# A change to a kernel

A Trainium2 kernel in Tile for eight cores. Each change is traced through the code before it is run; then its result is given, and at the end why.

## The inputs

From the reference program:

~~~python
kernel_name = 'mk_seq_postln_d1_jaxref_r8_38e36b'
~~~

The reference program's inputs, by name, type and shape, before any split over the cores:

~~~text
L0_attn_x: bfloat16 [32, 256, 128]
L0_attn_in_proj_w: bfloat16 [512, 128]
L0_attn_in_proj_b: bfloat16 [512]
L0_attn_conv_w: bfloat16 [256, 1, 4]
L0_attn_conv_b: bfloat16 [256]
L0_attn_A_log: bfloat16 [256, 16]
L0_attn_B_param: bfloat16 [256, 16]
L0_attn_C_param: bfloat16 [256, 16]
L0_attn_log_dt: bfloat16 [256]
L0_attn_out_proj_w: bfloat16 [128, 256]
L0_attn_out_proj_b: bfloat16 [128]
L0_ffn_shared_w1: bfloat16 [256, 128]
L0_ffn_shared_w2: bfloat16 [128, 256]
L0_ffn_expert_w1: bfloat16 [8, 256, 128]
L0_ffn_expert_w2: bfloat16 [8, 128, 256]
L0_ffn_router_w: bfloat16 [8, 128]
L0_ffn_ln_gamma: bfloat16 [128]
L0_ffn_ln_beta: bfloat16 [128]
~~~

## The kernel

This version passes the check below. Lines that stand in the diff are not repeated here, as marked.

~~~python
import concourse.bass as bass
from concourse import mybir
from concourse.masks import make_identity
BF = mybir.dt.bfloat16
F32 = mybir.dt.float32
ALU = mybir.AluOpType
ACTF = mybir.ActivationFunctionType
AX = mybir.AxisListType.X
PSUM = bass.MemoryType.PSUM
SHARD = ("core_a", "core_b", "hbm")
EPS = 1e-5
def input_shard_spec():
    return {
        "L0_attn_x": (SHARD, None, None),
        "L0_attn_A_log": (SHARD, None),
        "L0_attn_B_param": (SHARD, None),
        "L0_attn_C_param": (SHARD, None),
        "L0_attn_log_dt": (SHARD,),
        "L0_ffn_expert_w1": (SHARD, None, None),
        "L0_ffn_expert_w2": (SHARD, None, None),
    }
def kernel(tc, ins, outs):
    nc = tc.nc
    with (
        tc.sbuf_pool(name="cst", bufs=1) as cp,
        tc.sbuf_pool(name="wk", bufs=2) as wk,
        tc.tile_pool(name="psz", bufs=4, space=PSUM) as psz,
        tc.tile_pool(name="psa", bufs=2, space=PSUM) as psa,
        tc.tile_pool(name="psm", bufs=2, space=PSUM) as psm,
        nc.allow_non_contiguous_dma(reason="small parameter vectors, toeplitz reads"),
    ):
        _body(tc, nc, ins, outs[0], cp, wk, psz, psa, psm)
def _body(tc, nc, ins, out, cp, wk, psz, psa, psm):
    A = {k.replace("L0_attn_", "").replace("L0_ffn_", ""): v for k, v in ins.items()}
    kscr = nc.dram_tensor("kscr", [32, 320], BF)
    def sb(shape, dt, name):
        return cp.tile(shape, dt, name=name)
    EWall = sb([128, 8, 4, 128], BF, "EWall")
    U = [sb([128, 1024], BF, f"U{c}") for c in range(2)]
    Yr = [sb([128, 4, 256], BF, f"Yr{i}") for i in range(2)]
    OUTg = [sb([128, 8, 2, 128], BF, f"OUTg{b}") for b in range(4)]
    kpar = sb([4, 4, 128], BF, "kpar")
    ldt = sb([4, 8], BF, "ldt")
    xs = sb([128, 4, 2, 128], BF, "xs")
    wx = sb([128, 2, 2, 128], BF, "wx")
    cw = sb([128, 2, 4], BF, "cw")
    cb = sb([128, 2], BF, "cb")
    ib = sb([128, 2], BF, "ib")
    ibr = sb([1, 256], BF, "ibr")
    gb = sb([128, 2], BF, "gb")
    wq = sb([128, 2, 4, 128], BF, "wq")
    opw = sb([128, 256], BF, "opw")
    rw = sb([8, 128], BF, "rw")
    bo = sb([128, 128], BF, "bo")
    ipw = A["in_proj_w"]
    warm = sb([128, 512], BF, "warm")
    ident = sb([128, 128], BF, "ident")
    tau = sb([128, 256], F32, "tau")
    xT = sb([128, 4, 259], BF, "xT")
    ones1 = sb([1, 1], BF, "ones1")
    kmask = sb([128, 4, 32], BF, "kmask")
    kpad = sb([32, 320], BF, "kpad")
# ... lines 63 to 68 stand in the diff
                          in_=A["x"].rearrange("b (p t) d -> p b (t d)", t=2))
        nc.scalar.dma_start(out=ldt[:], in_=A["log_dt"].rearrange("(g c) -> g c", g=4))
        make_identity(nc, ident[:])
        nc.sync.dma_start(out=kpar[:, 0, :], in_=A["A_log"].rearrange("(g c) n -> g (c n)", g=4))
        nc.scalar.dma_start(out=cw[:].rearrange("p c t -> p (c t)"),
# ... lines 74 to 228 stand in the diff
                w2 = A[n2]
                if o == 0:
                    w1 = w1.rearrange("e f d -> (e f) d")
                    w2 = w2.rearrange("e f d -> (e f) d")
                nc.sync.dma_start(out=wq[:, o, 0:2, :], in_=w1.rearrange("(h p) d -> p h d", h=2))
# ... lines 234 to 239 stand in the diff
                    nc.tensor.matmul(pwm[:], warm[:, 0:128], warm[:], start=True, stop=True)
            warmup(5)
            nc.vector.tensor_copy(kpar[:, 3, :].rearrange("g (c n) -> g c n", n=16),
                                  ldt[:].unsqueeze(2).broadcast_to([4, 8, 16]))
            kp2 = psm.tile([128, 4, 4], BF, name="kp2", tag="m")
            for i in (0, 3):
                nc.tensor.transpose(kp2[:, i, :], kpar[:, i, :], ident[0:4, 0:4])
            rate = sb([128, 4], F32, "rate")
            edt = sb([128, 4], F32, "edt")
            wgt = sb([128, 4], F32, "wgt")
            kps = sb([128, 4, 4], F32, "kps")
            nc.vector.tensor_copy(kps[:, 0::3, :], kp2[:, 0::3, :])
            nc.vector.tensor_tensor(rate[:], kps[:, 0, :], kps[:, 3, :], ALU.add)
            nc.scalar.activation(edt[:], kps[:, 3, :], ACTF.Exp)
            nc.scalar.activation(rate[:], rate[:], ACTF.Exp)
            kE = sb([128, 4, 256], BF, "kE")
            for g in range(4):
                nc.scalar.activation(kE[:, g, :], tau[:], ACTF.Exp, scale=rate[:, g:g + 1])
            WT = sb([128, 2, 4, 128], BF, "WT")
            W2T = sb([128, 8, 4, 8], BF, "W2T")
            def wtap(ct):
                pw = psm.tile([128, 4, 128], F32, name="pw", tag="m")
                nc.tensor.matmul(pw[:], wx[:, 0, ct, :], diag[:, ct], start=True, stop=True)
                if ct == 0:
                    nc.vector.tensor_copy(WT[:, ct], pw[:])
                else:
                    nc.scalar.copy(WT[:, ct], pw[:])
            for bp in range(2):
                px = psz.tile([128, 2, 2, 128], BF, name="px", tag="z")
                for b in range(2):
                    for tt in range(2):
                        nc.tensor.transpose(px[:, b, tt, :], xs[:, 2 * bp + b, tt, :], ident[:])
                nc.vector.tensor_copy(xT[:, 2 * bp:2 * bp + 2, 3:259].rearrange("k b (p t) -> k b p t", t=2),
                                      px[:].rearrange("k b t p -> k b p t"))
            klhs = sb([128, 4, 32], BF, "klhs")
            kp3 = psm.tile([128, 2, 4], BF, name="kp3", tag="m")
# ... lines 276 to 284 stand in the diff
            pc = sb([128, 2, 3], F32, "pc")
            cws = sb([128, 2], F32, "cws")
            nc.vector.tensor_tensor(cwf[:], cw[:], ib[:].unsqueeze(2).broadcast_to([128, 2, 4]), ALU.mult)
            nc.vector.tensor_copy(pc[:, :, 2:3], cwf[:, :, 0:1])
            nc.vector.tensor_reduce(cws[:], cwf[:], AX, ALU.add)
            nc.vector.tensor_tensor(pc[:, :, 1:2], pc[:, :, 2:3], cwf[:, :, 1:2], ALU.add)
            nc.vector.tensor_tensor(bu[:], cws[:], cb[:], ALU.add)
            nc.vector.tensor_tensor(pc[:, :, 0:1], pc[:, :, 1:2], cwf[:, :, 2:3], ALU.add)
            sc = sb([128, 2, 3], F32, "sc")
            hs = sb([128, 2, 3], F32, "hs")
            nhs = sb([128, 2, 3], F32, "nhs")
            EW = sb([128, 2, 4, 128], BF, "EW")
            qa = [sb([128, 4, 128], BF, f"qa{o}") for o in range(2)]
            qb = [sb([128, 4, 128], BF, f"qb{o}") for o in range(2)]
            def quant1(o):
                nc.vector.tensor_reduce(sc[:, o, 0:2], wq[:, o, 0:2, :], AX, ALU.add, apply_absolute_value=True)
                nc.vector.tensor_reduce(sc[:, o, 2:3], wq[:, o, 2:4, :].rearrange("p h d -> p (h d)"), AX, ALU.add,
                                        apply_absolute_value=True)
            def quant2(o):
                nc.vector.tensor_scalar(sc[:, o, 0:2], sc[:, o, 0:2], 1.0 / 128, EPS, ALU.mult, ALU.max)
                nc.vector.tensor_scalar(sc[:, o, 2:3], sc[:, o, 2:3], 1.0 / 256, EPS, ALU.mult, ALU.max)
                nc.vector.tensor_scalar(hs[:, o], sc[:, o], 0.5, None, ALU.mult)
                nc.vector.tensor_scalar(nhs[:, o], sc[:, o], -0.5, None, ALU.mult)
            def quant3(o, j):
                lo, hi = ((0, 1), (1, 2), (2, 4))[j]
                nc.vector.tensor_scalar(qa[o][:, lo:hi, :], wq[:, o, lo:hi, :], hs[:, o, j:j + 1], sc[:, o, j:j + 1],
                                        ALU.is_gt, ALU.mult)
                nc.vector.tensor_scalar(qb[o][:, lo:hi, :], wq[:, o, lo:hi, :], nhs[:, o, j:j + 1], sc[:, o, j:j + 1],
                                        ALU.is_lt, ALU.mult)
            def quant4(o):
                nc.vector.tensor_tensor(qa[o][:], qa[o][:], qb[o][:], ALU.subtract)
            def quant_t(o):
                pe = psm.tile([128, 4, 128], BF, name="pe", tag="m")
                for j in range(4):
                    nc.tensor.transpose(pe[:, j, :], qa[o][:, j, :], ident[:])
                nc.vector.tensor_copy(EW[:, o], pe[:])
            u = [sb([128, 4, 256], BF, f"u{c}") for c in range(2)]
            T = [sb([128, 8, 256], BF, f"T{q}") for q in range(2)]
            def loadT(eng, q, h):
                eng.dma_start(out=T[q][64 * h:64 * h + 64], in_=bass.AP(kscr[:, :].tensor, 1 + (16 * h + 8 * q) * 320,
                                                                        [[1, 64], [320, 8], [1, 256]]))
            def upart(ct, bp):
                pu = psz.tile([128, 2, 256], F32, name="pu", tag="z")
                for k in range(4):
                    nc.tensor.matmul(pu[:], WT[:, ct, k, :], xT[:, bp * 2:bp * 2 + 2, k:k + 256], start=(k == 0),
                                     stop=(k == 3))
                nc.vector.tensor_tensor(pu[:, :, 0:3], pu[:, :, 0:3], pc[:, ct, :].unsqueeze(1).broadcast_to([128, 2, 3]),
                                        ALU.subtract)
                nc.scalar.activation(u[ct][:, bp * 2:bp * 2 + 2, ::-1], pu[:], ACTF.Silu, bias=bu[:, ct:ct + 1])
            def usend(ct):
                return cc.remote_dma_broadcast_einops(
                    U[ct][:], u[ct][:].rearrange("p b t -> p (b t)"),
                    remote_sem=cc.sems[ct], rearrange="R (S a) f -> S (R a) f", sizes={"a": 16})
            upart(0, 0)
            kps2 = psm.tile([32, 256], F32, name="kps2", tag="m")
            for g in range(4):
                nc.tensor.matmul(kps2[:], klhs[:, g, :], kE[:, g, :], start=(g == 0), stop=(g == 3))
            nc.vector.tensor_copy(kpad[:, 64:320], kps2[:])
            nc.sync.dma_start(out=kscr[:, :], in_=kpad[:])
            quant1(0)
            upart(0, 1)
            uinc = [usend(0)]
            quant2(0)
            quant3(0, 0)
            upart(1, 0)
            quant3(0, 1)
            quant3(0, 2)
            upart(1, 1)
            uinc.append(usend(1))
            nc.sync.dma_start(out=rw[:], in_=A["router_w"][:, :])
            nc.sync.dma_start(out=bo[:], in_=A["out_proj_b"].rearrange("(o d) -> o d", o=1).broadcast_to([128, 128]))
            for q in range(2):
                for h in range(2):
                    loadT(nc.sync, q, h)
            nc.sync.dma_start(out=gb[:, 0:1], in_=A["ln_gamma"].rearrange("(p o) -> p o", o=1))
            nc.sync.dma_start(out=gb[:, 1:2], in_=A["ln_beta"].rearrange("(p o) -> p o", o=1))
            pw2 = psm.tile([128, 2, 128], BF, name="pw2", tag="m")
            for ct in range(2):
# ... lines 363 to 380 stand in the diff
            quant_t(0)
            gate2 = [sb([128, 2, 2, 256], BF, f"gate2{i}") for i in range(2)]
            def gates(q, h):
                pg = psz.tile([128, 2, 256], F32, name="pg", tag="z")
                for ii in range(2):
                    i = 4 * h + 2 * q + ii
                    for b in range(4):
                        nc.tensor.matmul(pg[32 * b:32 * b + 32, ii, :], W2T[:, i].rearrange("k j r -> k (j r)"),
                                         xT[:, b, 3:259], start=True, stop=True, tile_position=(0, 32 * b))
                for ii in range(2):
                    i = 4 * h + 2 * q + ii
                    nc.scalar.activation(gate2[q][:, h, ii], pg[:, ii], ACTF.Silu, bias=b2[:, i:i + 1])
            UT = [sb([128, 4, 8, 4, 8], BF, f"UT{c}") for c in range(2)]
            idh = ident[:].rearrange("p (r h a) -> p h r a", r=8, h=2)
            idm = sb([128, 2, 64], BF, "idm")
            nc.vector.tensor_copy(idm[:].rearrange("p h (r a) -> p h r a", r=8), idh)
            cen = sb([128, 128], BF, "cen")
            nc.vector.tensor_tensor(cen[:], ident[:], onesm[:], ALU.subtract)
            def utrans(ct, kk):
                pt = psz.tile([128, 2, 4, 64], F32, name="pt", tag="z")
                for k2 in range(2):
                    k = 2 * kk + k2
                    for b in range(4):
                        s0 = b * 256 + (3 - k) * 64
                        for h in range(2):
                            nc.tensor.matmul(pt[64 * h:64 * h + 64, k2, b, :], U[ct][:, s0:s0 + 64], idm[:, h],
                                             start=True, stop=True, tile_position=(0, 64 * h))
                dst = UT[ct][:, 2 * kk:2 * kk + 2].rearrange("s k a b r -> s k b r a")
                src = pt[:].rearrange("s k b (r a) -> s k b r a", r=8)
                for k2 in range(2):
                    if kk == 0 or ct == 0:
                        nc.vector.tensor_copy(dst[:, k2], src[:, k2])
                    else:
                        nc.scalar.copy(dst[:, k2], src[:, k2])
            opT = sb([128, 8, 128], BF, "opT")
# ... lines 416 to 422 stand in the diff
            gates(0, 1)
            cc.wait_inc(cc.sems[0], uinc[0], acquire=[U[0][:]])
            utrans(0, 0)
            utrans(0, 1)
            gates(1, 0)
            gates(1, 1)
            quant1(1)
            quant2(1)
            cc.wait_inc(cc.sems[1], uinc[1], acquire=[U[1][:]])
            utrans(1, 0)
            utrans(1, 1)
            opw_t(0)
            opw_t(1)
            po2 = psm.tile([128, 8], BF, name="po2", tag="m")
            nc.tensor.transpose(po2[:], rw[:], ident[0:8, 0:8])
            rwT = sb([128, 8], BF, "rwT")
            nc.vector.tensor_copy(rwT[:], po2[:])
            bom = sb([128, 1], F32, "bom")
            nc.vector.tensor_reduce(bom[:], bo[:], AX, ALU.add)
            nc.vector.tensor_scalar(bom[:], bom[:], 1.0 / 128, None, ALU.mult)
            bo4 = sb([128, 2, 128], BF, "bo4")
            nc.vector.tensor_scalar(bo4[:], bo[:].unsqueeze(1).broadcast_to([128, 2, 128]), bom[:, 0:1], None, ALU.subtract)
# ... lines 445 to 450 stand in the diff
                pY = [psz.tile([128, 2, 256], F32, name="pY", tag="z") for _ in range(2)]
                for ii in range(2):
                    for k in range(4):
                        for j in range(4):
                            for h in range(2):
                                ap = 2 * (2 * q + ii) + j // 2
                                nc.tensor.matmul(
                                    pY[h][32 * j:32 * j + 32, ii, 64 * k:256],
                                    UT[j % 2][64 * h:64 * h + 64, k, ap].rearrange("s b r -> s (b r)"),
                                    T[q][64 * h:64 * h + 64, 4 * ii + j, 0:256 - 64 * k],
                                    start=(k == 0), stop=(k == 3), tile_position=(64 * h, 32 * j))
                nc.vector.tensor_copy(Ys[q][:, 0], pY[0][:])
                nc.scalar.copy(Ys[q][:, 1], pY[1][:])
                yinc.append(cc.remote_dma_broadcast_einops(
                    Yr[q][:].rearrange("p i t -> p (i t)"), Ys[q][:].rearrange("p h i t -> p (h i t)"),
                    remote_sem=cc.sems[2 + q], rearrange="R (j b S) f -> S (b j R) f", sizes={"j": 4, "b": 4}))
            einc = cc.remote_dma_broadcast_einops(
                EWall[:].rearrange("p r j k -> p r (j k)"), EW[:, 0].rearrange("p j k -> p (j k)"),
                remote_sem=cc.sems[4], repeat="R p f -> S p R f")
            prv = [psz.tile([128, 256], F32, name="pr", tag="z") for b in range(4)]
            for b in range(4):
                nc.tensor.matmul(prv[b][:], onesm[:], bo4[:].rearrange("o t d -> o (t d)"), start=True, stop=False)
# ... lines 473 to 480 stand in the diff
                g = wk.tile([128, 4, 256], BF, name="g", tag="g")
                nc.vector.tensor_tensor(g[:], Yr[q][:], gate2[q][:].rearrange("p h i t -> p (h i) t"), ALU.mult)
                for h in range(2):
                    for ii in range(2):
                        for tt in range(2):
                            for b in range(4):
                                nc.tensor.matmul(prv[b][:, tt * 128:tt * 128 + 128], g[32 * b:32 * b + 32, 2 * h + ii, tt::2],
                                                 opT[32 * b:32 * b + 32, 4 * h + 2 * q + ii, :], start=False,
                                                 stop=(q == 1 and h == 1 and ii == 1 and tt == 1), tile_position=(32 * b, 0))
            cc.wait_inc(cc.sems[4], einc, acquire=[EWall[:]])
            for b in range(4):
                nc.scalar.copy(hc[:, b].rearrange("p t d -> p (t d)"), prv[b][:])
# ... lines 493 to 501 stand in the diff
                return
            c, e = steps[k]
            if e == 8:
                return
            n = 2 * chunks[c][1]
            d = C[c]
            M = wk.tile([128, n * 128], BF, name="M", tag=f"M{n}", bufs=4)
            hm = wk.tile([128, n * 128], BF, name="hm", tag=f"hm{n}", bufs=3)
            (nc.gpsimd if c == 1 and e % 2 else nc.vector).tensor_scalar(M[:], d["vb"][:], float(8 - e), None,
                                                                         ALU.is_equal)
            nc.vector.tensor_tensor(hm[:], d["hT"][:], M[:], ALU.mult)
            st8[k, "hm"] = hm
        def w1(k):
            c, e = steps[k]
            n = 2 * chunks[c][1]
            N = n * 128
            d = C[c]
            W = EW[:, 1] if e == 8 else EWall[:, e]
            rhs = d["hT"] if e == 8 else st8[k, "hm"]
            se = wk.tile([128, 2, N], BF, name="se", tag=f"se{n}", bufs=2)
            if n == 2:
                pz = psz.tile([128, 2, N], F32, name="pz", tag="z")
                for f in range(2):
                    nc.tensor.matmul(pz[:, f, :], W[:, f, :], rhs[:], start=True, stop=True)
                nc.scalar.activation(se[:], pz[:], ACTF.Silu)
            else:
                for f in range(2):
                    pz = psz.tile([128, N], F32, name="pz", tag="z")
                    nc.tensor.matmul(pz[:], W[:, f, :], rhs[:], start=True, stop=True)
                    nc.scalar.activation(se[:, f, :], pz[:], ACTF.Silu)
            st8[k, "se"] = se
        def w2(k):
            if k < 0:
                return
            c, e = steps[k]
            b0, nb = chunks[c]
            n = 2 * nb
            d = C[c]
            W = EW[:, 1] if e == 8 else EWall[:, e]
            se = st8[k, "se"]
            if e == 8:
                acc = d["pS"] = psm.tile([128, n, 128], F32, name="pS", tag="m")
                for t in range(n):
                    nc.tensor.matmul(acc[:, t, :], d["dx"][t][:], hc[:, b0 + t // 2, t % 2, :], start=(t == 0), stop=False)
            elif e == 0:
                acc = d["pR"] = psa.tile([128, n, 128], F32, name="pR", tag="r")
            else:
                acc = d["pR"]
            for t in range(n):
                for f in range(2):
                    nc.tensor.matmul(acc[:, t, :], se[:, f, t * 128:(t + 1) * 128], W[:, 2 + f, :],
                                     start=(e == 0 and t == 0 and f == 0),
                                     stop=(e in (7, 8) and t == n - 1 and f == 1))
        steps = [(c, e) for c in range(3) for e in (8, 0, 1, 2, 3, 4, 5, 6, 7)]
        fill = {
            1: [lambda: shared_out(0), lambda: ln1(1), lambda: stats(3)],
            2: [lambda: router1(1), lambda: resid(1)],
            4: [lambda: gate(0)],
            5: [lambda: ln1(2)],
            6: [lambda: router1(2), lambda: resid(2)],
            9: [lambda: send(0, final(0))],
            10: [lambda: shared_out(1)],
            12: [lambda: gate(1), lambda: gate(2)],
            18: [lambda: send(1, final(1))],
            19: [lambda: shared_out(2)],
        }
        resid(0)
        stats(2)
        for k in range(len(steps)):
            w1(k)
            w2(k - 1)
            masked(k + 1)
            for f in fill.get(k, ()):
                f()
        w2(len(steps) - 1)
        send(2, final(2))
~~~

## The check

Each version is built for the chip and then run in the instruction-level simulator with its race detector on. The run must end, and the outputs must be finite and agree with the reference within bounds. A version can fail by a data race, a semaphore race, a deadlock, NaN or inf, wrong values, a read of memory that it has not written, or a refusal by the build. The simulator fills memory that was never written with NaN and refuses most reads of bytes that still belong to an earlier tile. Tile gives a tile its slot at its first write; tiles of one tag take their slots in the order in which the code first writes them, while other ready work may be reordered; a deadlock over slots is found when the kernel is built. The race detector takes semaphore waits and drains, with what follows from them, as order. Queue order serves between TensorE's matmuls and transposes, except in the row-tile case below; on another engine it does not order a compute instruction's write after an earlier compute instruction's read, whatever the distance. It also counts as data races, when nothing orders them, two engines on one PSUM bank and 32-partition quadrant, reads included; two matmuls from different row tiles of one tiling mode into one bank and quadrant; and two Pool instructions in which different Q7 cores both read or both write the same 16 partitions, the cores being counted from each operand's start partition. A wait on an engine's compute instruction covers its earlier compute instructions. Most reads of SBUF or PSUM bytes last written under another tensor's name are refused, padding included.

## Change 1, to the kernel above

~~~diff
--- before.py
+++ after.py
@@ -63,6 +63,133 @@
     onesm = sb([128, 128], BF, "onesm")
     mhalf = sb([128, 8], F32, "mhalf")
     vidx = sb([128, 4, 8], F32, "vidx")
+    chunks = [(0, 2), (2, 1), (3, 1)]
+    hc = sb([128, 4, 2, 128], BF, "hc")
+    C = [dict() for _ in chunks]
+    mv = [wk.tile([128, 2, 2], F32, name="mv", tag=f"mv{b}", bufs=1) for b in range(4)]
+    s = [wk.tile([128, 2], F32, name="s", tag=f"s{b}", bufs=1) for b in range(4)]
+    s1 = [wk.tile([128, 2], F32, name="s1", tag=f"s1{b}", bufs=1) for b in range(4)]
+    def stats(b):
+        st = wk.tile([128, 2, 6], F32, name="st", tag="st")
+        va = wk.tile([128, 2], F32, name="va", tag="va")
+        for t in range(2):
+            nc.vector.bn_stats(st[:, t, :], hc[:, b, t, :])
+        for t in range(2):
+            nc.vector.bn_aggr(mv[b][:, t, :], st[:, t, :])
+        nc.vector.tensor_scalar(va[:], mv[b][:, :, 1], 1.0 + EPS, EPS * EPS, ALU.mult, ALU.add)
+        nc.gpsimd.tensor_tensor(s[b][:], va[:], mhalf[:, 0:2], ALU.pow)
+    def ln1(c):
+        b0, nb = chunks[c]
+        n = 2 * nb
+        d = C[c]
+        ph = psm.tile([128, n, 128], F32, name="ph", tag="m")
+        for t in range(n):
+            b = b0 + t // 2
+            dg = wk.tile([128, 128], BF, name="dg", tag="dg", bufs=4)
+            if c == 0 and t % 2:
+                nc.scalar.mul(dg[:], ident[:], s[b][:, t % 2:t % 2 + 1])
+            else:
+                nc.vector.tensor_scalar(dg[:], ident[:], s[b][:, t % 2:t % 2 + 1], None, ALU.mult)
+            nc.tensor.matmul(ph[:, t, :], hc[:, b, t % 2, :], dg[:], start=True, stop=True)
+        hT = wk.tile([128, n * 128], BF, name="hT", tag=f"hT{c}", bufs=1)
+        if c == 0:
+            nc.vector.tensor_scalar(hT[:, 0:256], ph[:, 0:2].rearrange("p t k -> p (t k)"), gbf[:, 0:1], gbf[:, 1:2],
+                                    ALU.mult, ALU.add)
+            nc.scalar.activation(hT[:, 256:512], ph[:, 2:4].rearrange("p t k -> p (t k)"), ACTF.Identity,
+                                 bias=gbf[:, 1:2], scale=gbf[:, 0:1])
+        else:
+            nc.vector.tensor_scalar(hT[:], ph[:].rearrange("p t k -> p (t k)"), gbf[:, 0:1], gbf[:, 1:2],
+                                    ALU.mult, ALU.add)
+        d["hT"] = hT
+    def resid(c):
+        b0, nb = chunks[c]
+        d = C[c]
+        d["dx"] = []
+        with tc.issue_after(d["anchor"].ins):
+            for b in range(b0, b0 + nb):
+                ve = wk.tile([128, 2], F32, name="ve", tag="ve")
+                nc.gpsimd.tensor_scalar(ve[:], mv[b][:, :, 1], EPS, None, ALU.add)
+                nc.gpsimd.tensor_tensor(s1[b][:], ve[:], mhalf[:, 0:2], ALU.pow)
+                for t in range(2):
+                    dx = wk.tile([128, 128], BF, name="dx", tag="dx", bufs=4)
+                    nc.gpsimd.tensor_scalar(dx[:], ident[:], s1[b][:, t:t + 1], None, ALU.mult)
+                    d["dx"].append(dx)
+    def router1(c):
+        d = C[c]
+        n = 2 * chunks[c][1]
+        pl = psm.tile([128, n, 8], F32, name="pl", tag="m")
+        for t in range(n):
+            nc.tensor.matmul(pl[:, t, :], d["hT"][:, t * 128:(t + 1) * 128], rwT[:], start=True, stop=True)
+        lm = wk.tile([128, n], F32, name="lm", tag=f"lm{c}", bufs=1)
+        dl = wk.tile([128, n, 8], F32, name="dl", tag=f"dl{c}", bufs=1)
+        vv = wk.tile([128, n, 8], F32, name="vv", tag=f"vv{c}", bufs=1)
+        v = wk.tile([128, n], BF, name="v", tag=f"v{c}", bufs=1)
+        nc.vector.tensor_reduce(lm[:], pl[:], AX, ALU.max)
+        nc.vector.tensor_tensor(dl[:], pl[:], lm[:].unsqueeze(2).broadcast_to([128, n, 8]), ALU.subtract)
+        nc.vector.scalar_tensor_tensor(vv[:], dl[:], 0.0, vidx[:, 0:n], ALU.is_ge, ALU.mult)
+        d["anchor"] = nc.vector.tensor_reduce(v[:], vv[:], AX, ALU.max)
+        d["v"], d["dl"] = v, dl
+        pv = psm.tile([128, n * 128], F32, name="pv", tag="m")
+        for t in range(n):
+            nc.tensor.matmul(pv[:, t * 128:(t + 1) * 128], d["v"][:, t:t + 1].broadcast_to([128, 128]), ident[:],
+                             start=True, stop=True)
+        vb = wk.tile([128, n * 128], BF, name="vb", tag=f"vb{c}", bufs=1)
+        nc.vector.tensor_copy(vb[:], pv[:])
+        d["vb"] = vb
+    def gate(c):
+        d = C[c]
+        n = 2 * chunks[c][1]
+        th = wk.tile([128, n, 8], F32, name="th", tag=f"th{c}", bufs=1)
+        den = wk.tile([128, n, 8], F32, name="den", tag=f"den{c}", bufs=1)
+        gs = wk.tile([128, n], F32, name="gs", tag=f"gs{c}", bufs=1)
+        nc.scalar.activation(th[:], d["dl"][:], ACTF.Tanh, scale=-0.5)
+        nc.gpsimd.tensor_scalar(den[:], th[:], 1.0, None, ALU.add)
+        nc.vector.reciprocal(den[:], den[:])
+        nc.gpsimd.tensor_scalar(th[:], th[:], -1.0, 1.0, ALU.mult, ALU.add)
+        nc.gpsimd.tensor_tensor(th[:], th[:], den[:], ALU.mult)
+        nc.vector.tensor_reduce(gs[:], th[:], AX, ALU.add)
+        nc.vector.reciprocal(gs[:], gs[:])
+        d["gate"] = gs
+    def shared_out(c):
+        d = C[c]
+        n = 2 * chunks[c][1]
+        sx = wk.tile([128, n, 128], F32, name="sx", tag=f"sx{c}", bufs=1)
+        nc.scalar.copy(sx[:], d["pS"][:])
+        d["sx"] = sx
+    def final(c):
+        d = C[c]
+        n = 2 * chunks[c][1]
+        pR = d["pR"]
+        st2 = wk.tile([128, n, 6], F32, name="st2", tag=f"st2{c}", bufs=1)
+        mv2 = wk.tile([128, n, 2], F32, name="mv2", tag=f"mv2{c}", bufs=1)
+        rs = wk.tile([128, n], F32, name="rs", tag=f"rs{c}", bufs=1)
+        zf = wk.tile([128, n, 128], F32, name="zf", tag=f"zf{c}", bufs=1)
+        OUT = wk.tile([128, n, 128], BF, name="OUT", tag=f"OUT{c}", bufs=1)
+        for t in range(n):
+            nc.vector.scalar_tensor_tensor(zf[:, t, :], pR[:, t, :], d["gate"][:, t:t + 1], d["sx"][:, t, :],
+                                           ALU.mult, ALU.add)
+        for t in range(n):
+            nc.vector.bn_stats(st2[:, t, :], zf[:, t, :])
+        for t in range(n):
+            nc.vector.bn_aggr(mv2[:, t, :], st2[:, t, :])
+        nc.vector.tensor_scalar(rs[:], mv2[:, :, 1], EPS, None, ALU.add)
+        nc.gpsimd.tensor_tensor(rs[:], rs[:], mhalf[:, 0:n], ALU.pow)
+        for t in range(n):
+            nc.vector.tensor_scalar(OUT[:, t, :], zf[:, t, :], mv2[:, t, 0:1], rs[:, t:t + 1],
+                                    ALU.subtract, ALU.mult)
+        return OUT
+    def send(c, OUT):
+        b0, nb = chunks[c]
+        for i in range(nb):
+            b = b0 + i
+            sem = co.sems[b]
+            inc = co.remote_dma_broadcast_einops(
+                OUTg[b][:].rearrange("p r t d -> p r (t d)"),
+                OUT[:, 2 * i:2 * i + 2].rearrange("p t d -> p (t d)"),
+                remote_sem=sem, repeat="R p f -> S p R f")
+            co.wait_inc(sem, inc, acquire=[OUTg[b][:]])
+            nc.sync.dma_start(out=out.rearrange("(r b) (p t) d -> b p r (t d)", b=4, t=2)[b],
+                              in_=OUTg[b][:].rearrange("p r t d -> p r (t d)"))
     with tc.manual_schedule():
         nc.vector.memset(warm[:], 0.0)
         nc.sync.dma_start(out=xs[:].rearrange("p b t d -> p b (t d)"),
@@ -74,155 +201,31 @@
                             in_=A["conv_w"].rearrange("(p c) o t -> p (c o t)", c=2))
         nc.gpsimd.iota(tau[:], [[1, 256]], base=0, channel_multiplier=0, allow_small_or_imprecise_dtypes=True)
         nc.gpsimd.memset(xT[:, :, 0:3], 0.0)
-    with tc.collective(replica_groups=[list(range(8))], sems=8,
-                       shared_outs=[EWall[:], U[0][:], U[1][:], Yr[0][:], Yr[1][:], *[o[:] for o in OUTg]]) as cc:
-        chunks = [(0, 2), (2, 1), (3, 1)]
-        hc = sb([128, 4, 2, 128], BF, "hc")
-        C = [dict() for _ in chunks]
-        mv = [wk.tile([128, 2, 2], F32, name="mv", tag=f"mv{b}", bufs=1) for b in range(4)]
-        s = [wk.tile([128, 2], F32, name="s", tag=f"s{b}", bufs=1) for b in range(4)]
-        s1 = [wk.tile([128, 2], F32, name="s1", tag=f"s1{b}", bufs=1) for b in range(4)]
-        def stats(b):
-            st = wk.tile([128, 2, 6], F32, name="st", tag="st")
-            va = wk.tile([128, 2], F32, name="va", tag="va")
-            for t in range(2):
-                nc.vector.bn_stats(st[:, t, :], hc[:, b, t, :])
-            for t in range(2):
-                nc.vector.bn_aggr(mv[b][:, t, :], st[:, t, :])
-            nc.vector.tensor_scalar(va[:], mv[b][:, :, 1], 1.0 + EPS, EPS * EPS, ALU.mult, ALU.add)
-            nc.gpsimd.tensor_tensor(s[b][:], va[:], mhalf[:, 0:2], ALU.pow)
-        def ln1(c):
-            b0, nb = chunks[c]
-            n = 2 * nb
-            d = C[c]
-            ph = psm.tile([128, n, 128], F32, name="ph", tag="m")
-            for t in range(n):
-                b = b0 + t // 2
-                dg = wk.tile([128, 128], BF, name="dg", tag="dg", bufs=4)
-                if c == 0 and t % 2:
-                    nc.scalar.mul(dg[:], ident[:], s[b][:, t % 2:t % 2 + 1])
-                else:
-                    nc.vector.tensor_scalar(dg[:], ident[:], s[b][:, t % 2:t % 2 + 1], None, ALU.mult)
-                nc.tensor.matmul(ph[:, t, :], hc[:, b, t % 2, :], dg[:], start=True, stop=True)
-            hT = wk.tile([128, n * 128], BF, name="hT", tag=f"hT{c}", bufs=1)
-            if c == 0:
-                nc.vector.tensor_scalar(hT[:, 0:256], ph[:, 0:2].rearrange("p t k -> p (t k)"), gbf[:, 0:1], gbf[:, 1:2],
-                                        ALU.mult, ALU.add)
-                nc.scalar.activation(hT[:, 256:512], ph[:, 2:4].rearrange("p t k -> p (t k)"), ACTF.Identity,
-                                     bias=gbf[:, 1:2], scale=gbf[:, 0:1])
-            else:
-                nc.vector.tensor_scalar(hT[:], ph[:].rearrange("p t k -> p (t k)"), gbf[:, 0:1], gbf[:, 1:2],
-                                        ALU.mult, ALU.add)
-            d["hT"] = hT
-        def resid(c):
-            b0, nb = chunks[c]
-            d = C[c]
-            d["dx"] = []
-            for b in range(b0, b0 + nb):
-                ve = wk.tile([128, 2], F32, name="ve", tag="ve")
-                nc.gpsimd.tensor_scalar(ve[:], mv[b][:, :, 1], EPS, None, ALU.add)
-                nc.gpsimd.tensor_tensor(s1[b][:], ve[:], mhalf[:, 0:2], ALU.pow)
-                for t in range(2):
-                    dx = wk.tile([128, 128], BF, name="dx", tag="dx", bufs=4)
-                    nc.gpsimd.tensor_scalar(dx[:], ident[:], s1[b][:, t:t + 1], None, ALU.mult)
-                    d["dx"].append(dx)
-        def router1(c):
-            d = C[c]
-            n = 2 * chunks[c][1]
-            pl = psm.tile([128, n, 8], F32, name="pl", tag="m")
-            for t in range(n):
-                nc.tensor.matmul(pl[:, t, :], d["hT"][:, t * 128:(t + 1) * 128], rwT[:], start=True, stop=True)
-            lm = wk.tile([128, n], F32, name="lm", tag=f"lm{c}", bufs=1)
-            dl = wk.tile([128, n, 8], F32, name="dl", tag=f"dl{c}", bufs=1)
-            vv = wk.tile([128, n, 8], F32, name="vv", tag=f"vv{c}", bufs=1)
-            v = wk.tile([128, n], BF, name="v", tag=f"v{c}", bufs=1)
-            nc.vector.tensor_reduce(lm[:], pl[:], AX, ALU.max)
-            nc.vector.tensor_tensor(dl[:], pl[:], lm[:].unsqueeze(2).broadcast_to([128, n, 8]), ALU.subtract)
-            nc.vector.scalar_tensor_tensor(vv[:], dl[:], 0.0, vidx[:, 0:n], ALU.is_ge, ALU.mult)
-            nc.vector.tensor_reduce(v[:], vv[:], AX, ALU.max)
-            d["v"], d["dl"] = v, dl
-            pv = psm.tile([128, n * 128], F32, name="pv", tag="m")
-            for t in range(n):
-                nc.tensor.matmul(pv[:, t * 128:(t + 1) * 128], d["v"][:, t:t + 1].broadcast_to([128, 128]), ident[:],
-                                 start=True, stop=True)
-            vb = wk.tile([128, n * 128], BF, name="vb", tag=f"vb{c}", bufs=1)
-            nc.vector.tensor_copy(vb[:], pv[:])
-            d["vb"] = vb
-        def gate(c):
-            d = C[c]
-            n = 2 * chunks[c][1]
-            th = wk.tile([128, n, 8], F32, name="th", tag=f"th{c}", bufs=1)
-            den = wk.tile([128, n, 8], F32, name="den", tag=f"den{c}", bufs=1)
-            gs = wk.tile([128, n], F32, name="gs", tag=f"gs{c}", bufs=1)
-            nc.scalar.activation(th[:], d["dl"][:], ACTF.Tanh, scale=-0.5)
-            nc.gpsimd.tensor_scalar(den[:], th[:], 1.0, None, ALU.add)
-            nc.vector.reciprocal(den[:], den[:])
-            nc.gpsimd.tensor_scalar(th[:], th[:], -1.0, 1.0, ALU.mult, ALU.add)
-            nc.gpsimd.tensor_tensor(th[:], th[:], den[:], ALU.mult)
-            nc.vector.tensor_reduce(gs[:], th[:], AX, ALU.add)
-            nc.vector.reciprocal(gs[:], gs[:])
-            d["gate"] = gs
-        def shared_out(c):
-            d = C[c]
-            n = 2 * chunks[c][1]
-            sx = wk.tile([128, n, 128], F32, name="sx", tag=f"sx{c}", bufs=1)
-            nc.scalar.copy(sx[:], d["pS"][:])
-            d["sx"] = sx
-        def final(c):
-            d = C[c]
-            n = 2 * chunks[c][1]
-            pR = d["pR"]
-            st2 = wk.tile([128, n, 6], F32, name="st2", tag=f"st2{c}", bufs=1)
-            mv2 = wk.tile([128, n, 2], F32, name="mv2", tag=f"mv2{c}", bufs=1)
-            rs = wk.tile([128, n], F32, name="rs", tag=f"rs{c}", bufs=1)
-            zf = wk.tile([128, n, 128], F32, name="zf", tag=f"zf{c}", bufs=1)
-            OUT = wk.tile([128, n, 128], BF, name="OUT", tag=f"OUT{c}", bufs=1)
-            for t in range(n):
-                nc.vector.scalar_tensor_tensor(zf[:, t, :], pR[:, t, :], d["gate"][:, t:t + 1], d["sx"][:, t, :],
-                                               ALU.mult, ALU.add)
-            for t in range(n):
-                nc.vector.bn_stats(st2[:, t, :], zf[:, t, :])
-            for t in range(n):
-                nc.vector.bn_aggr(mv2[:, t, :], st2[:, t, :])
-            nc.vector.tensor_scalar(rs[:], mv2[:, :, 1], EPS, None, ALU.add)
-            nc.gpsimd.tensor_tensor(rs[:], rs[:], mhalf[:, 0:n], ALU.pow)
-            for t in range(n):
-                nc.vector.tensor_scalar(OUT[:, t, :], zf[:, t, :], mv2[:, t, 0:1], rs[:, t:t + 1],
-                                        ALU.subtract, ALU.mult)
-            return OUT
-        def send(c, OUT):
-            b0, nb = chunks[c]
-            for i in range(nb):
-                b = b0 + i
-                sem = cc.sems[5 + c] if i == 0 else cc.sems[0]
-                inc = cc.remote_dma_broadcast_einops(
-                    OUTg[b][:].rearrange("p r t d -> p r (t d)"),
-                    OUT[:, 2 * i:2 * i + 2].rearrange("p t d -> p (t d)"),
-                    remote_sem=sem, repeat="R p f -> S p R f")
-                cc.wait_inc(sem, inc, acquire=[OUTg[b][:]])
-                nc.sync.dma_start(out=out.rearrange("(r b) (p t) d -> b p r (t d)", b=4, t=2)[b],
-                                  in_=OUTg[b][:].rearrange("p r t d -> p r (t d)"))
-        with tc.manual_schedule():
+        cctx = tc.collective(replica_groups=[list(range(8))], sems=5,
+                             shared_outs=[EWall[:], U[0][:], U[1][:], Yr[0][:], Yr[1][:]])
+        with cctx as cc:
             nc.sync.dma_start(out=wx[:, 0].rearrange("p c k -> p (c k)"),
                               in_=ipw[0:256, :].rearrange("(p c) k -> p (c k)", c=2))
             nc.sync.dma_start(out=kpar[:, 1, :], in_=A["B_param"].rearrange("(g c) n -> g (c n)", g=4))
             nc.sync.dma_start(out=kpar[:, 2, :], in_=A["C_param"].rearrange("(g c) n -> g (c n)", g=4))
             nc.gpsimd.dma_start(out=ib[:], in_=A["in_proj_b"][0:256].rearrange("(p c) -> p c", c=2))
             nc.gpsimd.dma_start(out=cb[:], in_=A["conv_b"].rearrange("(p c) -> p c", c=2))
+            diag = sb([128, 2, 4, 128], BF, "diag")
+            for ct in range(2):
+                nc.gpsimd.tensor_tensor(diag[:, ct], ident[:].unsqueeze(1).broadcast_to([128, 4, 128]),
+                                        cw[:, ct, :].unsqueeze(2).broadcast_to([128, 4, 128]), ALU.mult)
             nc.gpsimd.memset(kmask[:], 1.0)
             nc.gpsimd.affine_select(out=kmask[:], in_=kmask[:], pattern=[[128, 4], [-16, 32]], base=0,
                                     channel_multiplier=1, compare_op=ALU.is_ge, fill=0.0)
             nc.gpsimd.affine_select(out=kmask[:], in_=kmask[:], pattern=[[-128, 4], [16, 32]], base=15,
                                     channel_multiplier=-1, compare_op=ALU.is_ge, fill=0.0)
-            diag = sb([128, 2, 4, 128], BF, "diag")
-            for ct in range(2):
-                nc.gpsimd.tensor_tensor(diag[:, ct], ident[:].unsqueeze(1).broadcast_to([128, 4, 128]),
-                                        cw[:, ct, :].unsqueeze(2).broadcast_to([128, 4, 128]), ALU.mult)
             nc.gpsimd.dma_start(out=ibr[:], in_=A["in_proj_b"][256:512].rearrange("(o d) -> o d", o=1))
             nc.gpsimd.memset(ones1[:], 1.0)
             nc.gpsimd.memset(kpad[:, 0:64], 0.0)
             nc.gpsimd.memset(onesm[:], 1.0 / 128)
             nc.gpsimd.memset(mhalf[:], -0.5)
+            opb = sb([128, 8, 4, 8], BF, "opb")
+            ibp = sb([1, 8, 4, 8], BF, "ibp")
             nc.sync.dma_start(out=wx[:, 1], in_=ipw[256:512, :].rearrange("(c p) k -> p c k", c=2))
             for o, (n1, n2) in enumerate((("expert_w1", "expert_w2"), ("shared_w1", "shared_w2"))):
                 w1 = A[n1]
@@ -234,6 +237,8 @@
                 nc.sync.dma_start(out=wq[:, o, 2:4, :].rearrange("p h d -> p (h d)"), in_=w2[:, :])
                 if o == 0:
                     nc.sync.dma_start(out=opw[:], in_=A["out_proj_w"][:, :])
+            nc.gpsimd.tensor_copy(ibp[:], ibr[:].rearrange("o (r i j) -> o i j r", r=8, i=8))
+            nc.gpsimd.tensor_copy(opb[:], opw[:].rearrange("o (r i j) -> o i j r", r=8, i=8))
             pwm = psa.tile([128, 512], F32, name="pwm", tag="r")
             def warmup(n):
                 for _ in range(n):
@@ -276,9 +281,11 @@
             for i in (1, 2):
                 nc.tensor.transpose(kp3[:, i - 1, :], kpar[:, i, :], ident[0:4, 0:4])
             nc.vector.tensor_tensor(wgt[:], edt[:], kp3[:, 0, :], ALU.mult)
+            warmup(1)
             wtap(0)
             nc.vector.tensor_tensor(wgt[:], wgt[:], kp3[:, 1, :], ALU.mult)
             nc.vector.tensor_tensor(klhs[:], kmask[:], wgt[:].unsqueeze(2).broadcast_to([128, 4, 32]), ALU.mult)
+            warmup(1)
             wtap(1)
             cwf = sb([128, 2, 4], F32, "cwf")
             bu = sb([128, 2], F32, "bu")
@@ -363,18 +370,10 @@
                 nc.tensor.transpose(pw2[:, ct, :], wx[:, 1, ct, :], ident[:])
             nc.vector.tensor_copy(W2T[:].rearrange("k i j r -> k r i j"),
                                   pw2[:].rearrange("k c (r i j) -> k (c r) i j", r=4, i=8))
-            ibp = sb([1, 8, 4, 32], BF, "ibp")
-            for b in range(4):
-                nc.gpsimd.tensor_copy(ibp[:, :, b, :].rearrange("o i (j r) -> o i j r", j=4),
-                                      ibr[:].rearrange("o (r i j) -> o i j r", r=8, i=8))
-            opv = opw[:].rearrange("o (r i j) -> o i j r", r=8, i=8)
-            opb = sb([128, 8, 4, 32], BF, "opb")
-            for b in range(4):
-                nc.gpsimd.tensor_copy(opb[:, :, b, :].rearrange("o i (j r) -> o i j r", j=4), opv)
             nc.gpsimd.iota(vidx[:], [[0, 4], [-1, 8]], base=8, channel_multiplier=0, allow_small_or_imprecise_dtypes=True)
             pb2 = psm.tile([128, 8], F32, name="pb2", tag="m")
             for i in range(8):
-                nc.tensor.matmul(pb2[:, i:i + 1], ibp[:, i].rearrange("o b q -> o (b q)"), ones1[:], start=True, stop=True)
+                nc.tensor.matmul(pb2[:, i:i + 1], ibp[:, i].rearrange("o j r -> o (j r)").unsqueeze(1).broadcast_to([1, 4, 32]), ones1[:], start=True, stop=True)
             b2 = sb([128, 8], F32, "b2")
             nc.vector.tensor_copy(b2[:], pb2[:])
             quant4(0)
@@ -416,7 +415,7 @@
             def opw_t(h):
                 po = psm.tile([128, 4, 128], F32, name="po", tag="m")
                 for i in range(4):
-                    nc.tensor.matmul(po[:, i, :], opb[:, 4 * h + i].rearrange("o b q -> o (b q)"), cen[:], start=True,
+                    nc.tensor.matmul(po[:, i, :], opb[:, 4 * h + i].rearrange("o j r -> o (j r)").unsqueeze(1).broadcast_to([128, 4, 32]), cen[:], start=True,
                                      stop=True)
                 nc.scalar.copy(opT[:, 4 * h:4 * h + 4], po[:])
             gates(0, 0)
@@ -445,6 +444,7 @@
             gbf = sb([128, 2], F32, "gbf")
             nc.vector.tensor_copy(gbf[:], gb[:])
             quant3(1, 0)
+            quant3(1, 1)
             Ys = [sb([128, 2, 2, 256], BF, f"Ys{i}") for i in range(2)]
             yinc = []
             for q in range(2):
@@ -473,8 +473,8 @@
                 for tt in range(2):
                     nc.tensor.matmul(prv[b][:, tt * 128:tt * 128 + 128], xT[:, b, 3 + tt::2], cen[:], start=False,
                                      stop=False)
-            quant3(1, 1)
             quant3(1, 2)
+            quant4(1)
             warmup(3)
             for q in range(2):
                 cc.wait_inc(cc.sems[2 + q], yinc[q], acquire=[Yr[q][:]])
@@ -493,9 +493,9 @@
                 if b < 2:
                     stats(b)
             ln1(0)
-            quant4(1)
             quant_t(1)
             router1(0)
+    with tc.collective(replica_groups=[list(range(8))], sems=4, shared_outs=[o[:] for o in OUTg]) as co:
         st8 = {}
         def masked(k):
             if k >= len(steps):
~~~

### Trace

1. The hunks, in order.
- Hunk 1: the stage helpers (`stats` to `send`) and `chunks`, `hc`, `C`, `mv`, `s`, `s1` move up to `_body` level. `resid` gains `tc.issue_after(d["anchor"].ins)`. `router1` stores its last reduce as the anchor. `send` uses `co.sems[b]`.
- Hunk 2: the first collective is now entered inside the first `manual_schedule`, with `sems=5` and five shared buffers. `diag` is built before `kmask`. `opb` and `ibp` shrink to `[.., 8, 4, 8]`.
- Hunk 3: two Pool copies fill `ibp` and `opb` after the weight loads.
- Hunk 4: two `warmup(1)` calls, PSUM tag "r".
- Hunks 5 and 6: the old four-way copies go; `pb2` and `po` matmuls take a broadcast stationary operand.
- Hunks 7 to 9: `quant3(1, 1)` and `quant4(1)` move earlier. A second collective, `sems=4`, shares `OUTg` and holds the tail.

2. Names. The moved helpers use `gbf`, `rwT`, `vidx`, `mhalf`, `ident`, `co`. All are locals of `_body`, so the closures read them at call time. The first calls are `stats(b)` and `ln1(0)` near the end of the first collective; `gbf` is written by `nc.vector.tensor_copy(gbf[:], gb[:])` before that, and `rwT` from `po2` before that. `co` is first used in `send(0, final(0))` at k=9, inside `with ... as co`. The helpers no longer touch `cc`. Moving `wk.tile` calls earlier does not take slots, since slots come at the first write. Closed.

3. Indentation and scope. The body under `with cctx as cc:` stays at twelve columns, now within manual_schedule then collective. `with tc.collective(... ) as co:` returns to four columns and `st8 = {}` at eight is its body, so the tail remains outside the manual schedule as before. Nothing stands between the old first manual block and the new entry, so per-engine program order in that part is kept.

4. Does every semaphore of the first collective get waited? `usend(0)`, `usend(1)` use `cc.sems[0]`, `[1]`; `yinc` uses `[2]`, `[3]`; `einc` uses `[4]`. Five indices 0..4 fit `sems=5`. The waits are `cc.wait_inc(cc.sems[0], uinc[0], ...)`, `sems[1]`, the `q` loop on `sems[2 + q]`, and `sems[4]`. Each also acquires its buffer: U[0], U[1], Yr[0], Yr[1], EWall. So all incoming traffic has been waited for before the first collective closes.

5. The second collective: chunk 0 = (0, 2) sends b=0 on `co.sems[0]` and b=1 on `co.sems[1]`; chunk 1 sends b=2 on `[2]`; chunk 2 sends b=3 on `[3]`. Four indices fit `sems=4`, and each carries one send and one wait. The old reuse of `cc.sems[0]` for b=1 is gone, so one wait cannot be met by another send's increments. `OUTg` is listed in its shared buffers and is written only by these sends. The semaphores asked for, five and then four, are below the 256 on the core that the Trainium skill's overview gives, of which some are reserved.

6. Can a fast core write a slow core's `OUTg` too early? No other instruction writes or reads `OUTg` before `co`, so its bytes have no earlier user to protect. Whether the second collective's semaphores physically reuse the first's is decided in the builder, out of sight; by step 4 no increments of the first remain outstanding at this core when it leaves. EWall is read in the tail as `EWall[:, e]` after its collective has ended; it was acquired by the wait on `sems[4]`, and no later remote write targets it. No fault shown.

7. The anchor. `resid(0)` follows `router1(0)`; fill 2 and fill 6 call `router1(1)`, `resid(1)` and `router1(2)`, `resid(2)` in that order. The key exists each time. The anchor is a Vector instruction, while everything traced in the block is `nc.gpsimd`. `issue_after` adds edges only for instructions on the anchor's engine, so it adds none here. No cycle can come from it, and data order still comes from tile tracking of `mv`, `ve`, `s1` and `dx`.

8. `ibp` and `opb` contents. Old `ibp[:, i]` held four copies of the (j r) block, column b*32 + j*8 + r. New `ibp` is `[1, 8, 4, 8]`, filled by `ibr[:].rearrange("o (r i j) -> o i j r", r=8, i=8)`: shape (8, 4, 8), equal to the output. The operand flattens j, r (contiguous, 32) and repeats it with step 0 four times. Flattened columns again run b*32 + j*8 + r, 128 in all, so `pb2[:, i:i+1]` gets the same 128 partitions. The same holds for `opb` with K=128 and `po[:, i, :]`. For i=0, 4 and 7 only the start offset moves, by 64 bytes per i.

9. Is a stationary operand with dims [0,4],[1,32] legal? The Trainium skill's SBUF page says that an operand is one start address plus step/count pairs in a 4-D layout, with partitions from dim 0 only. This one has partition step of one row, then two element dims, so no dim moves between partitions. It has 128 columns, bf16. A zero-step stationary is already formed by `d["v"][:, t:t + 1].broadcast_to([128, 128])`, though as one free dim. Every other printed stationary operand is flattened to two dims, so whether the builder counts columns over two free dims is not printed. The ISA layout permits it, so the suspicion stays as a residual risk only.

10. Who writes the bytes first? `ibr` comes from the gpsimd DMA above the copy; `opw` from `nc.sync.dma_start(out=opw[:], ...)` in the o == 0 branch, also above. Tile inserts the waits. The Pool queue now waits for `opw` earlier, but those sync DMAs precede it and wait on no Pool result, so no cycle arises. `diag` needs `cw` and `ident`, both issued in the opening block. `kmask` after it has readers only at `klhs`. Every Pool operand here starts at partition 0, so each partition block is served by the same Q7 core throughout.

11. `warmup(1)` twice. `pwm` comes from `psa` tag "r", already written by `warmup(5)` and again by `warmup(3)` later, so its lifetime is unchanged. The matmul reads `warm`, memset at the start. Its bank is distinct from `kp3` and `pw` in `psm`, and the successive writes are TensorE instructions in queue order with full-array tiles. With tag "m" at two slots: `kp2`, `kp3`, `pw(0)` over `kp2`, `pw(1)` over `pw(0)` after the copy into `WT[:, 0]` reads it. The second `wgt` multiply, which reads `kp3`, still precedes `wtap(1)`.

12. The quantisation moves. `quant2(1)` is done before the Y stage. The order is now `quant3(1,0)`, `quant3(1,1)`, then `quant3(1,2)`, `quant4(1)`, then `quant_t(1)`. `quant4(1)` reads `qa[1]`, `qb[1]` rows 0..3, which the three ranges (0,1), (1,2), (2,4) have all written. `EW[:, 1]` is written by `quant_t(1)` before `w1(0)` with e == 8. Only a Vector order changes. The einc send reads `EW[:, 0]`, untouched.

13. Weighing. Allocation shrinks (`opb` from 2048 to 512 bytes per partition). The riskiest new access is the peers' write into `OUTg` under a second set of semaphores; the acquire in `co.wait_inc(sem, inc, acquire=[OUTg[b][:]])`, one send per semaphore, closes it. Remaining doubt lies with a collective entered inside a manual schedule and the two-dim stationary operand, both builder matters that no printed line contradicts. The forecast is a pass.

Verdict before the run: it passes the check (chance of passing: 77 in 100).

### Result

The version was refused by the build.

~~~text
AssertionError: matmul: the stationary operand (lhsT) lowers to [[256, 1], [0, 4], [1, 32]], which must be a [K, M] pattern with exactly one free dimension (got 3 dims including the partition dim); slice or rearrange lhsT so its free dims merge (the compiler back end: "RHS AP can only have one free dimension")
~~~

## Trying a fix

The message refuses a stationary operand [[256, 1], [0, 4], [1, 32]]. Shrunken `ibp` has 8*4*8 = 256 elements on one partition, so this is the `pb2` matmul: joined (j r) gives [1, 32], and `unsqueeze(1).broadcast_to([1, 4, 32])` puts [0, 4] before it. Step 0 cannot merge with a 32-long unit-step run, while the build takes one free dimension. Step 9 left this as a residual risk. The `po` matmul in `opw_t` has the same slip, on 128 partitions. A repair must fill the same 128 output partitions from a mergeable operand. Four matmuls per i, each 32 columns into partitions 32*b, do that, as `gates` already does with `W2T`. Restoring fourfold `ibp` and `opb` would also serve, but gives up the smaller tiles.

~~~diff
--- before.py
+++ after.py
@@ -374,5 +374,7 @@
             pb2 = psm.tile([128, 8], F32, name="pb2", tag="m")
             for i in range(8):
-                nc.tensor.matmul(pb2[:, i:i + 1], ibp[:, i].rearrange("o j r -> o (j r)").unsqueeze(1).broadcast_to([1, 4, 32]), ones1[:], start=True, stop=True)
+                for b in range(4):
+                    nc.tensor.matmul(pb2[32 * b:32 * b + 32, i:i + 1], ibp[:, i].rearrange("o j r -> o (j r)"), ones1[:],
+                                     start=True, stop=True, tile_position=(0, 32 * b))
             b2 = sb([128, 8], F32, "b2")
             nc.vector.tensor_copy(b2[:], pb2[:])
@@ -416,6 +418,7 @@
                 po = psm.tile([128, 4, 128], F32, name="po", tag="m")
                 for i in range(4):
-                    nc.tensor.matmul(po[:, i, :], opb[:, 4 * h + i].rearrange("o j r -> o (j r)").unsqueeze(1).broadcast_to([128, 4, 32]), cen[:], start=True,
-                                     stop=True)
+                    for b in range(4):
+                        nc.tensor.matmul(po[32 * b:32 * b + 32, i, :], opb[:, 4 * h + i].rearrange("o j r -> o (j r)"),
+                                         cen[:], start=True, stop=True, tile_position=(0, 32 * b))
                 nc.scalar.copy(opT[:, 4 * h:4 * h + 4], po[:])
             gates(0, 0)
~~~

Each stationary operand becomes one contiguous run of 32 columns. The four outputs cover disjoint quadrants, all from row tile 0, and no matmul accumulates, so values, slots and PSUM order stay as intended. `gates` shows the form for 128 rows. New risk lies in the one-row `ibp` operand with a tile position. The larger risk is a fault the refusal hid, in the collective inside the manual schedule or in the second collective. A pass is likelier than not. Chance of passing: 76 in 100.

The patched version passed the check.

The run confirms that one-run stationary operands of 32 columns satisfy the build and that the values hold in the check; the patched version was not run on a chip. The patch cures the fault and keeps the small `ibp` and `opb`. It gives up one matmul per i: `pb2` goes from 8 matmuls to 32, and the two `opw_t` calls together go from 8 to 32. Filling fourfold tiles before these matmuls is the other place to mend.

## Why change 1 failed

The rule comes from the message: a matmul's stationary operand has exactly one free dimension. The ISA's room for more dims does not lift it. Before the change the four copies lay in memory, so `rearrange("o b q -> o (b q)")` merged b, which stepped 32 over runs of 32, into one run of 128 columns. The refusal of the `po` matmul in its turn is likely, but was not run.

On a chip. The build refuses this version, so no program exists and nothing reaches a chip.

The trace in hindsight. Step 9 went wrong. It wrote out the exact pattern, "[0,4],[1,32]", saw that every other printed stationary operand is flattened, and still let it through because "The ISA layout permits it". A 4-D layout for operands in general does not say that the stationary operand may use all of it. `d["v"][:, t:t + 1].broadcast_to([128, 128])` is a single dim of step 0, so it was no precedent, as the step itself noted. Step 13 then ranked `OUTg` as the riskiest access.

Step 4 also overclaims: `cc.wait_inc` as called here only declares a gain, and later uses of the `acquire=` buffers wait. `EWall` is first read in the tail, so "waited for before the first collective closes" does not follow, and step 6 leaned on it. The patched version keeps those lines and passes the check.

To carry over. When a change replaces stored copies by a `broadcast_to` in a matmul's stationary operand, write out its step/count pairs and check that the free dims merge into one. A zero-step dim ahead of a contiguous run does not merge, and the message refuses two free dims there.
